# A change to a kernel

A Trainium2 kernel in Tile for eight cores. Each change is traced through the code before it is run; then its result is given, and at the end why.

## The inputs

From the reference program:

~~~python
kernel_name = 'mk_flamingo_gated_d1_seqx_r8_c1f298'
~~~

The reference program's inputs, by name, type and shape, before any split over the cores:

~~~text
x: bfloat16 [32, 64, 256]
ctx_2048: bfloat16 [32, 64, 256]
g_xattn: bfloat16 [1]
g_ffn: bfloat16 [1]
L0_xattn_Wq: bfloat16 [256, 256]
L0_xattn_bq: bfloat16 [256]
L0_xattn_Wkv: bfloat16 [256, 512]
L0_xattn_bkv: bfloat16 [512]
L0_xattn_Wp: bfloat16 [256, 256]
L0_xattn_bp: bfloat16 [256]
L0_ffn_router_weight: bfloat16 [8, 256]
L0_ffn_gate_up_proj: bfloat16 [8, 352, 256]
L0_ffn_down_proj: bfloat16 [8, 256, 176]
L0_ffn_sh_gate_w: bfloat16 [704, 256]
L0_ffn_sh_up_w: bfloat16 [704, 256]
L0_ffn_sh_down_w: bfloat16 [256, 704]
L0_ffn_shared_gate_w: bfloat16 [1, 256]
~~~

## The kernel

This version passes the check below.

~~~python
import numpy as np
import concourse.bass as bass
from concourse import mybir
from concourse.kernels.custom_comms.mesh import tile_mesh_allgather_device, tile_mesh_alltoall_device
AF = mybir.ActivationFunctionType
ALU = mybir.AluOpType
AX = mybir.AxisListType
ENG = mybir.EngineType
F32 = mybir.dt.float32
F16 = mybir.dt.float16
BF = mybir.dt.bfloat16
GROUPS = [list(range(8))]
CORE = ("core_a", "core_b", "hbm")
MAGIC = 12582912.0
NT = 16
LEAD = 7
def input_shard_spec():
    return {
        "L0_xattn_Wq": (None, CORE),
        "L0_xattn_bq": (CORE,),
    }
def kernel(tc, ins, outs):
    nc = tc.nc
    x = ins["x"][:, :, :].rearrange("b s d -> (b s) d")
    ctx = ins["ctx_2048"][:, :, :].rearrange("b s d -> (b s) d")
    out = outs[0][:, :, :].rearrange("b s d -> (b s) d")
    Wq, bq = ins["L0_xattn_Wq"], ins["L0_xattn_bq"]
    Wkv, bkv = ins["L0_xattn_Wkv"], ins["L0_xattn_bkv"]
    Wp, bp = ins["L0_xattn_Wp"], ins["L0_xattn_bp"]
    rw, gup, dwn = ins["L0_ffn_router_weight"], ins["L0_ffn_gate_up_proj"], ins["L0_ffn_down_proj"]
    sg, su, sd = ins["L0_ffn_sh_gate_w"], ins["L0_ffn_sh_up_w"], ins["L0_ffn_sh_down_w"]
    sgw = ins["L0_ffn_shared_gate_w"]
    pid = nc.partition_id()
    cst_np = np.zeros((128, 291), np.float32)
    cst_np[:, 0:128] = np.eye(128)
    for h in range(2):
        for d in range(16):
            cst_np[h * 16 + d, 128 + h * 32 + d] = 1.0
            cst_np[h * 32 + d, 257 + h * 16 + d] = 1.0
        cst_np[64 + h * 32, 289 + h] = 1.0
    cst_np[64:, 256] = 255.0
    cst_d = nc.inline_tensor(cst_np, name="cst_c")
    ind_np = np.zeros((128, 2176), np.float16)
    for f in range(2112):
        ind_np[min(f // 176, 8), f] = 1.0
    ind_d = nc.inline_tensor(ind_np, name="ind_c")
    dd = nc.dram_tensor("down_cols", [256, 2176], BF)
    with (
        tc.sbuf_pool(name="const", bufs=1) as cp,
        tc.sbuf_pool(name="work", bufs=2) as wp,
        tc.sbuf_pool(name="epool", bufs=11) as ep,
        tc.psum_pool(name="ps1", bufs=2) as ps1,
        tc.psum_pool(name="ps2", bufs=3) as ps2,
        tc.psum_pool(name="ps3", bufs=1) as ps3,
    ):
        ctxT = cp.tile([128, 2, 2048], BF, name="ctxT")
        xT = cp.tile([128, 2, 2048], BF, name="xT")
        sqT = cp.tile([128, 2, 2048], BF, name="sqT")
        wkv = cp.tile([128, 2, 64], BF, name="wkv")
        bkv_s = cp.tile([128, 64], BF, name="bkv_s")
        wq = cp.tile([128, 2, 32], BF, name="wq")
        cst = cp.tile([128, 291], F32, name="cst")
        bqb = cp.tile([128, 32], BF, name="bqb")
        gts = cp.tile([128, 2], BF, name="gts")
        bpb = cp.tile([128, 256], BF, name="bpb")
        wps = cp.tile([128, 2, 256], BF, name="wps")
        rws = cp.tile([9, 256], BF, name="rws")
        xown = cp.tile([128, 2, 256], BF, name="xown")
        wgT = cp.tile([128, 2, 2112], BF, name="wgT")
        wuT = cp.tile([128, 2, 2112], BF, name="wuT")
        dT = cp.tile([128, 17, 256], BF, name="dT")
        ind = cp.tile([128, 17, 128], F16, name="ind")
        ident = cst[:, 0:128]
        nc.vector.memset(bkv_s[:], 0.0)
        def tr(eng, dst, src, r0, r1):
            eng.dma_start_transpose(out=dst[:, :, r0:r1], in_=src[r0:r1, :])
        tbl = cp.tile([1, 1], F32, name="tbl")
        tbl2 = cp.tile([1, 1], F32, name="tbl2")
        nc.vector.memset(tbl[:], 0.0)
        xh = cp.tile([128, 2, 256], BF, name="xh")
        tr(nc.sync, ctxT, ctx, 0, 512)
        with nc.allow_non_contiguous_dma(reason="column slices of the kv weights"):
            for p in range(2):
                nc.scalar.dma_start(
                    out=wkv[:, :, p * 32 : p * 32 + 32],
                    in_=Wkv[:, bass.ds(pid * 32 + p * 256, 32)].rearrange("(k p) n -> p k n", p=128),
                )
            nc.scalar.dma_start(
                out=bkv_s[0:1, :],
                in_=bkv[:].rearrange("(p n) -> p n", p=2)[:, bass.ds(pid * 32, 32)].unsqueeze(0),
            )
        nc.scalar.activation(tbl[:], tbl[:], AF.Sqrt)
        nc.gpsimd.dma_start(out=wq[:], in_=Wq[:, :].rearrange("(k p) n -> p k n", p=128))
        nc.gpsimd.dma_start(out=xh[:], in_=x[0:256, :].rearrange("(t p) d -> p t d", p=128))
        nc.gpsimd.dma_start(out=cst[:], in_=cst_d[:, :])
        nc.gpsimd.dma_start(out=bqb[:], in_=bq[:].partition_broadcast(128))
        tr(nc.sync, xT, x, 0, 256)
        tr(nc.sync, ctxT, ctx, 512, 1024)
        tr(nc.sync, ctxT, ctx, 1024, 1536)
        tr(nc.sync, ctxT, ctx, 1536, 2048)
        tr(nc.sync, xT, x, 256, 1024)
        tr(nc.sync, xT, x, 1024, 2048)
        nc.sync.dma_start(out=gts[:, 0:1], in_=ins["g_xattn"][:].partition_broadcast(128))
        nc.sync.dma_start(out=gts[:, 1:2], in_=ins["g_ffn"][:].partition_broadcast(128))
        nc.sync.dma_start(out=rws[0:8, :], in_=rw[:, :])
        nc.sync.dma_start(out=rws[8:9, :], in_=sgw[:, :])
        nc.sync.dma_start(out=bpb[:], in_=bp[:].partition_broadcast(128))
        nc.sync.dma_start(out=wps[:], in_=Wp[:, :].rearrange("(k p) n -> p k n", p=128))
        for g in range(2):
            nc.sync.dma_start(out=xown[:, g, :], in_=x[bass.ds(pid * 128 + g * 1024, 128), :])
        nc.sync.dma_start(
            out=dd[:, 0:1408].rearrange("h (e i) -> h e i", e=8), in_=dwn[:, :, :].rearrange("e h i -> h e i")
        )
        nc.sync.dma_start(out=dd[:, 1408:2112], in_=sd[:, :])
        nc.sync.dma_start(out=dd[:, 2112:2176], in_=sd[:, 0:64])
        for e in range(8):
            nc.sync.dma_start_transpose(out=wgT[:, :, e * 176 : (e + 1) * 176], in_=gup[e, 0:176, :])
            nc.sync.dma_start_transpose(out=wuT[:, :, e * 176 : (e + 1) * 176], in_=gup[e, 176:352, :])
        nc.sync.dma_start_transpose(out=wgT[:, :, 1408:2112], in_=sg[:, :])
        nc.sync.dma_start_transpose(out=wuT[:, :, 1408:2112], in_=su[:, :])
        nc.sync.dma_start_transpose(out=dT[:], in_=dd[:, :])
        nc.sync.dma_start(out=ind[:], in_=ind_d[:, :].rearrange("e (c r) -> e c r", r=128))
        zer = cp.tile([128, 512], BF, name="zer")
        nc.vector.memset(zer[:], 0.0)
        sel0 = cp.tile([128, 128], BF, name="sel0")
        nc.vector.memset(sel0[:], 0.0)
        nc.vector.memset(sel0[0:1, :], 1.0)
        ones32 = cp.tile([32, 128], F32, name="ones32")
        nc.vector.memset(ones32[:], 1.0)
        o256 = cp.tile([128, 128], BF, name="o256")
        nc.vector.memset(o256[:], 1.0 / 256.0)
        n1024 = cp.tile([128, 128], F16, name="n1024")
        nc.vector.memset(n1024[:], -1024.0)
        ident16 = cp.tile([128, 128], F16, name="ident16")
        one16 = cp.tile([128, 1], BF, name="one16")
        nc.vector.memset(one16[:], 1.0 / 256.0)
        mhalf = cp.tile([128, NT], F32, name="mhalf")
        nc.vector.memset(mhalf[:], -0.5)
        Kn = cp.tile([128, NT, 2, 64], BF, name="Kn")
        Qn = cp.tile([128, NT, 2, 64], BF, name="Qn")
        nc.gpsimd.memset(Kn[:, :, :, 50:64], 0.0)
        nc.gpsimd.memset(Kn[:, :, :, 48:50], 1.0)
        nc.gpsimd.memset(Qn[:, :, :, 48:64], 0.0)
        Vst = cp.tile([128, NT, 128], F16, name="Vst")
        nc.gpsimd.memset(Vst[:, :, 64:128], 1.0)
        for h in range(2):
            nc.gpsimd.memset(Vst[:, :, h * 32 + 16 : h * 32 + 32], 0.0)
        identb = cp.tile([128, 128], BF, name="identb")
        bq4 = cp.tile([128, 32], F32, name="bq4")
        wc = cp.tile([128, 2, 32], F32, name="wc")
        wch = cp.tile([128, 2, 2, 33], BF, name="wch")
        cms = cp.tile([128, 32], F32, name="cms")
        nc.vector.memset(wch[:, 0, :, 32:33], 1.0 / 256.0)
        nc.vector.memset(wch[:, 1, :, 32:33], 0.0)
        KT = cp.tile([128, 2048], BF, name="KT")
        ks = cp.tile([128, NT, 64], F32, name="ks")
        rs = cp.tile([128, NT], F32, name="rs")
        qs = cp.tile([128, NT, 34], F32, name="qs")
        QT = cp.tile([128, 36, 128], BF, name="QT")
        svc = cp.tile([128, 1], F32, name="svc")
        gat = cp.tile([128, 34], F32, name="gat")
        vsum = cp.tile([128, 64], F16, name="vsum")
        tg = cp.tile([128, 2], F32, name="tg")
        rwT = cp.tile([128, 2, 9], F32, name="rwT")
        osend = [cp.tile([128, 8, 18], F32, name=f"osend{g}") for g in range(2)]
        orecv = [cp.tile([128, 8, 18], F32, name=f"orecv{g}") for g in range(2)]
        def quant(src, dst, n, order, name, te):
            sh = [128, n, 2, 16]
            lo_at, hi2_at = (16, 32) if order == "k" else (32, 16)
            am, sc, ri = (cp.tile([128, n, 2], F32, name=f"{v}{name}") for v in ("am", "sc", "ri"))
            qi, qh = (cp.tile(sh, F32, name=f"{v}{name}") for v in ("qi", "qh"))
            nc.vector.tensor_reduce(am[:], src, AX.X, ALU.max, apply_absolute_value=True)
            yield
            nc.vector.tensor_scalar(sc[:], am[:], 1.0 / 127.0, 1e-8, ALU.mult, ALU.max)
            yield
            nc.vector.reciprocal(ri[:], sc[:])
            yield
            te.tensor_tensor(qi[:], src, ri[:].unsqueeze(3).to_broadcast(sh), ALU.mult)
            yield
            nc.vector.tensor_scalar(qi[:], qi[:], MAGIC, MAGIC + 127.0, ALU.add, ALU.min)
            yield
            nc.vector.tensor_scalar(qi[:], qi[:], MAGIC - 127.0, MAGIC, ALU.max, ALU.subtract)
            yield
            hi = dst[:, :, :, 0:16]
            scb = sc[:].unsqueeze(3).to_broadcast(sh)
            if te is nc.vector:
                nc.vector.tensor_tensor(hi, qi[:], scb, ALU.mult)
            te.tensor_tensor(qh[:], qi[:], scb, ALU.mult)
            yield
            if te is not nc.vector:
                nc.scalar.copy(hi, qh[:])
                yield
            te.tensor_tensor(dst[:, :, :, lo_at : lo_at + 16], qh[:], hi, ALU.subtract)
            nc.scalar.copy(dst[:, :, :, hi2_at : hi2_at + 16], hi)
            yield
        def run(*gens, steps=None):
            gens = list(gens)
            n = 0
            while gens and (steps is None or n < steps):
                for g in list(gens):
                    try:
                        next(g)
                    except StopIteration:
                        gens.remove(g)
                n += 1
        V = {}
        def k_proj(q):
            pool, tag = (ps1, "s1") if q < 2 else (ps2, "s2")
            kv = pool.tile([128, 4, 64], F32, tag=tag, name="kvp")
            for j in range(4):
                t = q * 4 + j
                for k in range(2):
                    nc.tensor.matmul(
                        kv[:, j, :], ctxT[:, k, t * 128 : (t + 1) * 128], wkv[:, k, :], start=(k == 0), stop=False
                    )
                nc.tensor.matmul(kv[:, j, :], sel0[:], bkv_s[:], start=False, stop=True)
            nc.scalar.copy(ks[:, q * 4 : q * 4 + 4, :], kv[:])
        def k_quant(q):
            src = ks[:, q * 4 : q * 4 + 4, 0:32].rearrange("p t (h d) -> p t h d", h=2)
            return quant(src, Kn[:, q * 4 : q * 4 + 4, :, :], 4, "k", f"k{q}", nc.vector)
        def k_trans(q):
            tp = ps2.tile([128, 512], BF, tag="s2", name="ktp")
            for j in range(4):
                nc.tensor.transpose(
                    tp[:, j * 128 : (j + 1) * 128], Kn[:, q * 4 + j, :, :].rearrange("p h c -> p (h c)"), identb[:]
                )
            nc.scalar.copy(KT[:, q * 512 : (q + 1) * 512], tp[:])
        def squares(t0, n):
            c = slice(t0 * 128, (t0 + n) * 128)
            if t0 == 2:
                nc.gpsimd.tensor_tensor(sqT[:, :, c], xT[:, :, c], xT[:, :, c], ALU.mult)
            else:
                nc.scalar.activation(sqT[:, :, c], xT[:, :, c], AF.Square)
        def q_proj(t0, n, j0=0, j1=None):
            j1 = n if j1 is None else j1
            if j0 == 0:
                V["qp"] = ps2.tile([128, n, 34], F32, tag="s2", name="qp")
            qp = V["qp"]
            for j in range(j0, j1):
                c = slice((t0 + j) * 128, (t0 + j + 1) * 128)
                for k in range(2):
                    for s in range(2):
                        nc.tensor.matmul(
                            qp[:, j, 0:33],
                            xT[:, k, c],
                            wch[:, s, k, :],
                            start=(k == 0 and s == 0),
                            stop=(k == 1 and s == 1),
                        )
            for j in range(j0, j1):
                c = slice((t0 + j) * 128, (t0 + j + 1) * 128)
                for k in range(2):
                    nc.tensor.matmul(qp[:, j, 33:34], sqT[:, k, c], one16[:], start=(k == 0), stop=(k == 1))
            if j1 == n:
                nc.scalar.copy(qs[:, t0 : t0 + n, :], qp[:])
        def q_norm(t0, n):
            te = nc.gpsimd
            sl = slice(t0, t0 + n)
            m2 = cp.tile([128, n], F32, name=f"m2{t0}")
            v = cp.tile([128, n], F32, name=f"v{t0}")
            mean = qs[:, sl, 32]
            te.tensor_tensor(m2[:], mean, mean, ALU.mult)
            te.tensor_tensor(v[:], qs[:, sl, 33], m2[:], ALU.subtract)
            te.tensor_scalar(v[:], v[:], 0.0, 1e-5, ALU.max, ALU.add)
            nc.scalar.activation(m2[:], v[:], AF.Sqrt)
            yield
            nc.vector.reciprocal(rs[:, sl], m2[:])
            q = cp.tile([128, n, 32], F32, name=f"qn{t0}")
            te.tensor_tensor(q[:], qs[:, sl, 0:32], rs[:, sl].unsqueeze(2).to_broadcast([128, n, 32]), ALU.mult)
            te.tensor_tensor(q[:], q[:], bq4[:].unsqueeze(1).to_broadcast([128, n, 32]), ALU.add)
            yield
            src = q[:].rearrange("p t (h d) -> p t h d", h=2)
            yield from quant(src, Qn[:, sl, :, :], n, "q", f"q{t0}", te)
        def q_stats():
            st = cp.tile([128, 2, 6], F32, name="qst")
            mv = cp.tile([128, 2, 2], F32, name="qmv")
            nc.vector.bn_stats(st[:, 0, :], xh[:, 0, :])
            yield
            nc.vector.bn_stats(st[:, 1, :], xh[:, 1, :])
            yield
            for j in range(2):
                nc.vector.bn_aggr(mv[:, j, :], st[:, j, :])
            yield
            ve = cp.tile([128, 2], F32, name="qve")
            nc.vector.tensor_scalar(ve[:], mv[:, :, 1], 1e-5, None, ALU.add)
            nc.gpsimd.tensor_tensor(rs[:, 0:2], ve[:], mhalf[:, 0:2], ALU.pow)
            yield
        def q_weights(cm):
            nc.vector.tensor_copy(cms[:], cm[:])
            yield
            nc.vector.tensor_tensor(wc[:], wq[:], cms[:].unsqueeze(1).to_broadcast([128, 2, 32]), ALU.subtract)
            yield
            nc.vector.tensor_scalar(wc[:], wc[:], 0.25, None, ALU.mult)
            yield
            nc.vector.tensor_copy(wch[:, 0, :, 0:32], wc[:])
            yield
            nc.vector.tensor_tensor(wch[:, 1, :, 0:32], wc[:], wch[:, 0, :, 0:32], ALU.subtract)
            yield
        def q_first():
            qp = ps2.tile([128, 2, 32], F32, tag="s2", name="qp0")
            for j in range(2):
                c = slice(j * 128, (j + 1) * 128)
                for k in range(2):
                    for w in range(2):
                        nc.tensor.matmul(
                            qp[:, j, :],
                            xT[:, k, c],
                            wch[:, w, k, 0:32],
                            start=(k == 0 and w == 0),
                            stop=(k == 1 and w == 1),
                        )
            q = cp.tile([128, 2, 32], F32, name="qn0")
            V["q0"] = (qp, q)
        def q_first_quant():
            qp, q = V["q0"]
            for j in range(2):
                nc.vector.scalar_tensor_tensor(q[:, j, :], qp[:, j, :], rs[:, j : j + 1], bq4[:], ALU.mult, ALU.add)
            yield
            src = q[:].rearrange("p t (h d) -> p t h d", h=2)
            yield from quant(src, Qn[:, 0:2, :, :], 2, "q", "q0", nc.vector)
        def q_trans(t0, n):
            tp = ps2.tile([128, n * 128], BF, tag="s2", name="qtp")
            for j in range(n):
                nc.tensor.transpose(
                    tp[:, j * 128 : (j + 1) * 128], Qn[:, t0 + j, :, :].rearrange("p h c -> p (h c)"), identb[:]
                )
            nc.scalar.copy(
                QT[:].rearrange("p (s two) q -> p s two q", two=2)[:, t0 : t0 + n, 1, :],
                tp[:].rearrange("p (s q) -> p s q", q=128),
            )
        def v_scale(part):
            if part == 0:
                V["vam"] = vam = cp.tile([128, 32], F32, name="vam")
                nc.vector.tensor_reduce(
                    vam[:], ks[:, :, 32:64].rearrange("p t c -> p c t"), AX.X, ALU.max, apply_absolute_value=True
                )
                return
            vam = V["vam"]
            vp = ps3.tile([128, 512], F32, tag="acc", name="vp")
            nc.tensor.transpose(vp[0:32, 0:128], vam[:], ident)
            V["vp"] = vp
        def v_scales():
            V["sv"] = sv = cp.tile([32, 1], F32, name="sv")
            rv = cp.tile([32, 1], F32, name="rv")
            V["dg"] = dg = cp.tile([32, 32], F32, name="dg")
            nc.vector.tensor_reduce(sv[:], V["vp"][0:32, 0:128], AX.X, ALU.max)
            yield
            nc.vector.tensor_scalar(sv[:], sv[:], 1.0 / 127.0, 1e-8, ALU.mult, ALU.max)
            yield
            nc.vector.reciprocal(rv[:], sv[:])
            yield
            nc.vector.tensor_scalar(dg[:], cst[0:32, 0:32], rv[:], None, ALU.mult)
            yield
        def v_bcast():
            vp2 = ps3.tile([128, 512], F32, tag="acc", name="vp2")
            nc.tensor.matmul(vp2[:, 0:32], ones32[:], V["dg"][:], start=True, stop=True)
            nc.tensor.matmul(vp2[:, 32:33], cst[0:32, 128:256], V["sv"][:], start=True, stop=True)
            V["rvb"] = rvb = cp.tile([128, 33], F32, name="rvb")
            nc.scalar.copy(rvb[:], vp2[:, 0:33])
        def v_scaled():
            rvb = V["rvb"]
            vq = cp.tile([128, NT, 32], F32, name="vq")
            nc.gpsimd.tensor_tensor(
                vq[:], ks[:, :, 32:64], rvb[:, 0:32].unsqueeze(1).to_broadcast([128, NT, 32]), ALU.mult
            )
            nc.gpsimd.tensor_tensor(svc[:, 0:1], rvb[:, 32:33], cst[:, 256:257], ALU.add)
            nc.gpsimd.tensor_tensor(gat[:], cst[:, 257:291], svc[:].to_broadcast([128, 34]), ALU.mult)
            V["vq"] = vq
        def v_round():
            vq = V["vq"]
            nc.vector.tensor_scalar(vq[:], vq[:], MAGIC, MAGIC + 127.0, ALU.add, ALU.min)
            yield
            for h in range(2):
                nc.vector.tensor_scalar(
                    Vst[:, :, h * 32 : h * 32 + 16],
                    vq[:, :, h * 16 : h * 16 + 16],
                    MAGIC - 127.0,
                    MAGIC,
                    ALU.max,
                    ALU.subtract,
                )
            yield
        def v_sum():
            vsp = ps3.tile([128, 512], F32, tag="acc", name="vsp")
            for t in range(NT):
                nc.tensor.matmul(vsp[:, 0:64], ident16[:], Vst[:, t, 0:64], start=(t == 0), stop=(t == NT - 1))
            nc.scalar.copy(vsum[:], vsp[:, 0:64])
        mp, nm, Et, Rt, acc, accs = {}, {}, {}, {}, {}, {}
        S1 = {}
        def scores(i):
            t, kc = i // 4, i % 4
            S1[i] = s = ps1.tile([128, 2, 512], F32, tag="s1", name="s1")
            for _ in range(1 if 8 <= i < 15 else 0):
                for h in range(2):
                    r = slice(64 * h, 64 * h + 64)
                    nc.tensor.matmul(s[:, h, :], zer[r, 0:128], zer[r, :], start=True, stop=True)
            for h in range(2):
                nc.tensor.matmul(
                    s[:, h, :],
                    QT[64 * h : 64 * h + 64, 2 * t + 1, :],
                    KT[64 * h : 64 * h + 64, kc * 512 : (kc + 1) * 512],
                    start=True,
                    stop=True,
                )
        def row_max(i):
            t, kc = i // 4, i % 4
            if kc == 0:
                mp[t] = wp.tile([128, 4, 2], F32, name="mp")
            nc.vector.tensor_reduce(mp[t][:, kc, :], S1[i][:], AX.X, ALU.max)
            if kc == 3:
                nm[t] = wp.tile([128, 2], F32, name="nm")
                nc.vector.tensor_reduce(nm[t][:], mp[t][:].rearrange("p k h -> p h k"), AX.X, ALU.max, negate=True)
        def neg_max(t):
            eng = nc.vector if t == NT - 1 else nc.gpsimd
            eng.tensor_copy(Qn[:, t, :, 48:49], nm[t][:].unsqueeze(2))
            eng.tensor_tensor(Qn[:, t, :, 49:50], nm[t][:].unsqueeze(2), Qn[:, t, :, 48:49], ALU.subtract)
        def q2_trans(t):
            n = 2 if 2 <= t < NT - 2 else 1
            if t < 2:
                tp = ps3.tile([128, 2, 128], BF, tag="acc", name="q2p")
            else:
                if t == 2:
                    V["bank"] = ps3.tile([128, 512], F32, tag="acc", name="bank")
                tp = V["bank"][:, 256:384].bitcast(BF).rearrange("p (n q) -> p n q", n=2)
            for i in range(n):
                nc.tensor.transpose(tp[:, i, :], Qn[:, t + 2 * i, :, :].rearrange("p h c -> p (h c)"), identb[:])
            nc.scalar.copy(QT[:, 2 * t + 4 : 2 * t + 4 + n, :], tp[:, 0:n, :])
        def heat(n):
            w = [ps2.tile([128, 512], F32, tag="s2", name="heat") for _ in range(2)]
            for _ in range(n):
                for h in range(2):
                    r = slice(64 * h, 64 * h + 64)
                    nc.tensor.matmul(w[h][:], zer[r, 0:128], zer[r, :], start=True, stop=True)
        def scores_t(j, hold=False):
            tj, kj = j // 4, j % 4
            Et[j] = ep.tile([128, 2, 4, 128], F16, name="E")
            if j >= 58 and j % 2 == 0:
                s1 = ps1.tile([128, 2, 4, 128], F32, tag="s1", name="s1t")
                s2 = [s1[:, h, :, :] for h in range(2)]
            else:
                s2 = [ps2.tile([128, 4, 128], F32, tag="s2", name="s2") for _ in range(2)]
            for a in range(4):
                kt = kj * 4 + a
                for h in range(2):
                    nc.tensor.matmul(
                        s2[h][:, a, :],
                        KT[64 * h : 64 * h + 64, kt * 128 : (kt + 1) * 128],
                        QT[64 * h : 64 * h + 64, 2 * tj + 4, :],
                        start=True,
                        stop=True,
                    )
            for h in range(2):
                nc.scalar.activation(Et[j][:, h, :, :], s2[h] if j >= 58 and j % 2 == 0 else s2[h][:], AF.Exp)
            if not hold:
                round_t(j)
        def round_t(j):
            Rt[j] = ep.tile([128, 2, 4, 128], F16, name="R")
            eng = nc.vector if j >= 57 else nc.gpsimd
            eng.tensor_scalar(
                Rt[j][:].rearrange("p h a q -> p (h a q)"),
                Et[j][:].rearrange("p h a q -> p (h a q)"),
                255.0,
                1024.0,
                ALU.mult,
                ALU.add,
            )
        def units(js):
            return [(j, a) for j in js for a in range(4)]
        def values(js, us=None):
            for j, a in us or units(js):
                tj, kt = j // 4, (j % 4) * 4 + a
                if kt == 0:
                    acc[tj] = V["bank"][:, 128 * (tj % 2) : 128 * (tj % 2) + 128]
                    for m in range(2):
                        nc.tensor.matmul(
                            acc[tj][32 * m : 32 * m + 32, :],
                            vsum[:, 32 * m : 32 * m + 32],
                            n1024[:],
                            start=True,
                            stop=False,
                            skip_group_check=True,
                        )
                for m in range(4):
                    src = (Rt if m < 2 else Et)[j][:, m % 2, a, :]
                    nc.tensor.matmul(
                        acc[tj][32 * m : 32 * m + 32, :],
                        Vst[:, kt, 32 * m : 32 * m + 32],
                        src,
                        start=(kt == 0 and m >= 2),
                        stop=(kt == NT - 1),
                        skip_group_check=True,
                    )
        def drain(t):
            accs[t] = wp.tile([128, 128], F32, name="accs")
            (nc.scalar.copy if t < 12 or t == 14 else nc.vector.tensor_copy)(accs[t][:], acc[t])
        def out_trans(t):
            op = V["bank"][:, 384:418] if t < 12 else ps2.tile([128, 34], F32, tag="s2", name="op")[:]
            nc.tensor.matmul(op, accs[t][:], gat[:], start=True, stop=True)
            accs[t] = op
        def out_send(t):
            op = accs[t]
            o = osend[t // 8]
            copy = nc.scalar.copy if t < 12 or t == 14 else nc.vector.tensor_copy
            copy(o[:, t % 8, 0:16].bitcast(BF), op[:, 0:32])
            copy(o[:, t % 8, 16:18], op[:, 32:34])
        def exchange(g):
            tile_mesh_alltoall_device(tc, orecv[g][:], osend[g][:], replica_groups=GROUPS)
        F = [{}, {}]
        cbT = cp.tile([128, 128], F16, name="cbT")
        nc.gpsimd.memset(cbT[:], 0.0)
        def fps(g):
            return ps1 if g == 0 else ps2
        def ftag(g):
            return "s1" if g == 0 else "s2"
        def warm(g, n):
            if "z" not in F[g]:
                F[g]["z"] = ps3.tile([128, 256], F32, tag="acc", name="z")
                nc.tensor.matmul(F[g]["z"][:], zer[:, 0:128], zer[:, 0:256], start=True, stop=False)
                n -= 1
            for _ in range(n):
                nc.tensor.matmul(F[g]["z"][:], zer[:, 0:128], zer[:, 0:256], start=False, stop=False)
        def f_bias(g):
            F[g]["xb"] = xb = cp.tile([128, 256], F32, name=f"xb{g}")
            nc.vector.scalar_tensor_tensor(xb[:], bpb[:], tg[:, 0:1], xown[:, g, :], ALU.mult, ALU.add)
        def f_onorm(g):
            rz = wp.tile([128, 8, 2], F32, name="rz")
            F[g]["on"] = on = wp.tile([128, 8, 32], BF, name="on")
            nc.vector.reciprocal(rz[:], orecv[g][:, :, 16:18])
            nc.vector.tensor_tensor(
                on[:].rearrange("p r (h d) -> p r h d", h=2),
                orecv[g][:, :, 0:16].bitcast(BF).rearrange("p r (h d) -> p r h d", h=2),
                rz[:].unsqueeze(3).to_broadcast([128, 8, 2, 16]),
                ALU.mult,
            )
        def f_proj(g):
            on = F[g]["on"]
            tp = ps2.tile([128, 2, 128], BF, tag="s2", name="otp")
            for k in range(2):
                nc.tensor.transpose(tp[:, k, :], on[:].rearrange("p r c -> p (r c)")[:, k * 128 : (k + 1) * 128], identb[:])
            oT = wp.tile([128, 2, 128], BF, name="oT")
            (nc.scalar.copy if g == 0 else nc.vector.tensor_copy)(oT[:], tp[:])
            F[g]["oT"] = oT
        def f_wp(g):
            oT = F[g]["oT"]
            y = ps2.tile([128, 256], F32, tag="s2", name="y")
            for k in range(2):
                nc.tensor.matmul(y[:], oT[:, k, :], wps[:, k, :], start=(k == 0), stop=(k == 1))
            if g == 0:
                ys = cp.tile([128, 256], F32, name="ys")
                nc.scalar.copy(ys[:], y[:])
                y = ys
            F[g]["y"] = y
        def f_resid(g):
            F[g]["x1"] = x1 = cp.tile([128, 256], F32, name=f"x1{g}")
            nc.vector.scalar_tensor_tensor(x1[:], F[g]["y"][:], tg[:, 0:1], F[g]["xb"][:], ALU.mult, ALU.add)
            st2 = wp.tile([128, 6], F32, name="st2")
            F[g]["mv2"] = mv2 = wp.tile([128, 2], F32, name="mv2")
            nc.vector.bn_stats(st2[:], x1[:])
            nc.vector.bn_aggr(mv2[:], st2[:])
            F[g]["rstd"] = rstd = wp.tile([128, 1], F32, name="rstd")
            ve = wp.tile([128, 1], F32, name="ve")
            nc.vector.tensor_scalar(ve[:], mv2[:, 1:2], 1e-5, None, ALU.add)
            nc.gpsimd.tensor_tensor(rstd[:], ve[:], mhalf[:, 0:1], ALU.pow)
        def f_norm(g):
            F[g]["xcb"] = xcb = wp.tile([128, 256], BF, name="xcb")
            F[g]["xc"] = xc = wp.tile([128, 256], F32, name="xc")
            for o in (xcb, xc):
                (nc.gpsimd if g == 0 and o is xc else nc.vector).tensor_scalar(o[:], F[g]["x1"][:], F[g]["mv2"][:, 0:1], F[g]["rstd"][:], ALU.subtract, ALU.mult)
        def f_xt(g):
            if g == 0:
                xb = ps1.tile([128, 2, 128], BF, tag="s1", name="xbp")
            else:
                xb = ps2.tile([128, 2, 128], BF, tag="s2", name="xbp")
            for k in range(2):
                nc.tensor.transpose(xb[:, k, :], F[g]["xcb"][:, k * 128 : (k + 1) * 128], identb[:])
            F[g]["xnT"] = xnT = cp.tile([128, 2, 128], BF, name=f"xnT{g}")
            nc.scalar.copy(xnT[:], xb[:])
        def f_xft(g):
            xp = fps(g).tile([128, 2, 128], F32, tag=ftag(g), name="xp")
            for k in range(2):
                nc.tensor.transpose(xp[:, k, :], F[g]["xc"][:, k * 128 : (k + 1) * 128], ident)
            F[g]["xf"] = xf = wp.tile([128, 2, 128], F32, name="xf")
            (nc.scalar.copy if g == 0 else nc.vector.tensor_copy)(xf[:], xp[:])
        def f_route(g):
            xf = F[g]["xf"]
            lg = fps(g).tile([128, 9], F32, tag=ftag(g), name="lg")
            for k in range(2):
                nc.tensor.matmul(lg[:], xf[:, k, :], rwT[:, k, :], start=(k == 0), stop=(k == 1))
            F[g]["ls"] = ls = wp.tile([128, 9], F32, name="ls")
            nc.vector.tensor_copy(ls[:], lg[:])
            F[g]["m8"] = m8 = wp.tile([128, 8], F32, name="m8")
            nc.vector.max(m8[:], ls[:, 0:8])
            td2 = wp.tile([128, 2], F32, name="td2")
            nc.vector.tensor_tensor(td2[:, 0:1], m8[:, 0:1], m8[:, 1:2], ALU.subtract)
            nc.vector.tensor_copy(td2[:, 1:2], ls[:, 8:9])
            F[g]["td2"] = td2
        def f_tanh(g):
            td2 = F[g]["td2"]
            F[g]["th"] = th = wp.tile([128, 2], F32, name="th")
            nc.scalar.activation(th[:], td2[:], AF.Tanh, scale=0.5)
        def f_combine(g):
            ls, m8, th = F[g]["ls"], F[g]["m8"], F[g]["th"]
            eng = nc.gpsimd if g else nc.vector
            u2 = wp.tile([128, 1], F32, name="u2")
            eng.tensor_scalar(u2[:], th[:, 0:1], -0.5, 0.5, ALU.mult, ALU.add)
            F[g]["cb"] = cb = cp.tile([128, 9], F32, name=f"cb{g}")
            c2 = wp.tile([128, 8], F32, name="c2")
            eng.tensor_scalar(cb[:, 0:8], ls[:, 0:8], m8[:, 1:2], u2[:], ALU.is_ge, ALU.mult)
            eng.tensor_scalar(c2[:], ls[:, 0:8], m8[:, 0:1], th[:, 0:1], ALU.is_ge, ALU.mult)
            eng.tensor_tensor(cb[:, 0:8], cb[:, 0:8], c2[:], ALU.add)
            eng.tensor_scalar(cb[:, 8:9], th[:, 1:2], 0.5, 0.5, ALU.mult, ALU.add)
        def chunks(b):
            return range(4 * b, min(4 * b + 4, 17))
        def rows(c):
            return 128 if c < 16 else 64
        def f_cbt(g):
            tp = fps(g).tile([9, 128], F32, tag=ftag(g), name="cbp")
            nc.tensor.transpose(tp[:], F[g]["cb"][:], ident)
            nc.vector.tensor_copy(cbT[0:9, :], tp[:])
            F[g]["cbS"] = cp.tile([128, 17, 128], F16, name="cbS")
        def f_cbs(g, b, copy):
            p = ps2.tile([128, 4, 128], F32, tag="s2", name="cbb")
            cs = chunks(b)
            pr = rows(cs[0])
            for i, c in enumerate(cs):
                nc.tensor.matmul(p[0:pr, i, :], ind[:, c, 0:pr], cbT[:], start=True, stop=True)
            copy(F[g]["cbS"][0:pr, cs[0] : cs[-1] + 1, :], p[0:pr, 0 : len(cs), :])
        def f_gates(g, b, n=4):
            if g == 0 and b == 2:
                G = [ps2.tile([128, 4, 128], F32, tag="s2", name="G2") for _ in range(2)]
            else:
                G2 = ps1.tile([128, 2, 4, 128], F32, tag="s1", name="G")
                G = [G2[:, u, :, :] for u in range(2)]
            F[g]["G", b] = G
            f_gates2(g, b, chunks(b)[:n])
        def f_gates2(g, b, cs):
            G = F[g]["G", b]
            for c in cs:
                i = c - 4 * b
                pr = rows(c)
                for u, w in ((0, wgT), (1, wuT)):
                    for k in range(2):
                        nc.tensor.matmul(
                            G[u][0:pr, i, :],
                            w[:, k, c * 128 : c * 128 + pr],
                            F[g]["xnT"][:, k, :],
                            start=(k == 0),
                            stop=(k == 1),
                        )
        def f_act(g, b):
            G, cs = F[g]["G", b], chunks(b)
            n, pr = len(cs), rows(cs[0])
            sl = wp.tile([128, 4, 128], F32, name="sl")
            nc.scalar.activation(sl[0:pr, 0:n, :], G[0][0:pr, 0:n, :], AF.Silu)
            F[g]["h1", b] = h1 = cp.tile([128, 4, 128], BF, name=f"h1{b}")
            nc.vector.tensor_tensor(h1[0:pr, 0:n, :], sl[0:pr, 0:n, :], G[1][0:pr, 0:n, :], ALU.mult)
        def f_comb(g, b):
            cs = chunks(b)
            n, pr = len(cs), rows(cs[0])
            F[g]["hT", b] = hT = cp.tile([128, 4, 128], BF, name=f"hT{b}")
            nc.vector.tensor_tensor(
                hT[0:pr, 0:n, :], F[g]["h1", b][0:pr, 0:n, :], F[g]["cbS"][0:pr, cs[0] : cs[-1] + 1, :], ALU.mult
            )
        def f_down(g, b):
            first = "z" not in F[g]
            if first:
                F[g]["z"] = ps3.tile([128, 256], F32, tag="acc", name="z")
            for i, c in enumerate(chunks(b)):
                pr = rows(c)
                nc.tensor.matmul(
                    F[g]["z"][:], F[g]["hT", b][0:pr, i, :], dT[0:pr, c, :], start=first and c == 0, stop=(c == 16)
                )
        def f_out(g):
            F[g]["fo"] = fo = cp.tile([128, 256], BF, name=f"fo{g}")
            nc.vector.scalar_tensor_tensor(fo[:], F[g]["z"][:], tg[:, 1:2], F[g]["x1"][:], ALU.mult, ALU.add)
        def f_store(g):
            fa = cp.tile([128, 8, 256], BF, name=f"fa{g}")
            tile_mesh_allgather_device(tc, fa[:], F[g]["fo"][:], "R p f -> S p R f", replica_groups=GROUPS)
            nc.sync.dma_start(
                out=out[g * 1024 : (g + 1) * 1024, :].rearrange("(r p) d -> p r d", p=128), in_=fa[:]
            )
        with tc.manual_schedule(engines={ENG.PE, ENG.Activation, ENG.DVE, ENG.Pool}):
            wz = ps2.tile([128, 512], F32, tag="s2", name="wz")
            for _ in range(8):
                nc.tensor.matmul(wz[:], zer[:, 0:128], zer[:], start=True, stop=True)
            cm = ps3.tile([128, 32], F32, tag="acc", name="cm")
            for k in range(2):
                nc.tensor.matmul(cm[:], o256[:], wq[:, k, :], start=(k == 0), stop=(k == 1))
            run(q_weights(cm), q_stats())
            nc.gpsimd.tensor_copy(identb[:], ident)
            nc.gpsimd.tensor_copy(ident16[:], ident)
            nc.vector.tensor_scalar(bq4[:], bqb[:], 0.25, None, ALU.mult)
            kq = [k_quant(q) for q in range(4)]
            k_proj(0)
            q_first()
            k_proj(1)
            k_proj(2)
            qq0 = q_first_quant()
            run(kq[0], steps=2)
            run(kq[0], qq0)
            k_trans(0)
            q_trans(0, 2)
            k_proj(3)
            scores(0)
            squares(2, 6)
            run(kq[1], kq[2])
            k_trans(1)
            scores(1)
            k_trans(2)
            q_proj(2, 6)
            row_max(0)
            run(kq[3], steps=5)
            qq1 = q_norm(2, 6)
            run(qq1, steps=1)
            row_max(1)
            scores(2)
            run(kq[3])
            k_trans(3)
            heat(2)
            squares(8, 8)
            run(qq1, steps=1)
            row_max(2)
            scores(3)
            run(qq1, steps=4)
            row_max(3)
            pv_at, drain_at, op_at = {}, {}, {}
            for t in range(NT):
                p = {13: 66, 14: 69, 15: 71}.get(t, 4 * t + 15)
                u = units(range(4 * t, 4 * t + 4))
                cuts = (0, 6, 12, 16) if t < 13 else (0, 8, 16)
                for n in range(len(cuts) - 1):
                    pv_at[p + n] = u[cuts[n] : cuts[n + 1]]
                    if n:
                        del drain_at[p + n - 1]
                    drain_at[p + n] = t
                op_at[{12: 66, 13: 69, 14: 71, 15: 73}.get(t, p + 3)] = t
            q2_at = {4 * t + 5: t for t in range(1, NT - 1)}
            del q2_at[13]
            q2_at[14] = 2
            q2_at[65] = 15
            for i in range(4, 70):
                if i < 16:
                    scores(i)
                if i in (4, 5):
                    q_proj(8, 8, 4 * i - 16, 4 * i - 12)
                if i % 4 == 0 and i <= 64:
                    neg_max((i - 4) // 4)
                if i < 64:
                    row_max(i)
                if i == 4:
                    run(qq1, steps=4)
                    v_scale(0)
                if i == 5:
                    heat(2)
                    v_scale(1)
                    vs = v_scales()
                    run(qq1)
                    heat(2)
                if 5 <= i < 8:
                    run(vs, steps=1)
                if i == 6:
                    q2_trans(0)
                    q_trans(2, 2)
                    qq2 = q_norm(8, 8)
                    run(qq2, steps=1)
                    nc.scalar.activation(tg[:], gts[:], AF.Tanh)
                    heat(1)
                if i == 9:
                    v_bcast()
                    v_scaled()
                    vr = v_round()
                if LEAD < i <= LEAD + 8 or i - LEAD - 1 >= 57:
                    round_t(i - LEAD - 1)
                if 10 <= i < 12:
                    run(vr, steps=1)
                if i == 13:
                    v_sum()
                if 6 <= i < 20:
                    run(qq2, steps={7: 1, 8: 1, 9: 1, 10: 2, 13: 1, 14: 1, 18: 1}.get(i, 0))
                if i == 7:
                    run(vs, steps=1)
                if i in (21, 25):
                    run(qq2, steps=1)
                if i == 40:
                    rp = ps2.tile([128, 2, 16], BF, tag="s2", name="rp")
                    for k in range(2):
                        nc.tensor.transpose(rp[:, k, 0:9], rws[:, k * 128 : (k + 1) * 128], identb[0:9, 0:9])
                    nc.scalar.copy(rwT[:], rp[:, :, 0:9])
                if 0 <= i - LEAD < 64:
                    scores_t(i - LEAD, hold=i - LEAD < 8 or i - LEAD >= 57)
                if 16 <= i + 1 < 64:
                    scores(i + 1)
                if i in pv_at:
                    values(None, pv_at[i])
                if i == 65:
                    drain(12)
                    f_xft(0)
                if i in q2_at:
                    q2_trans(q2_at[i])
                if i in drain_at and i != 65:
                    drain(drain_at[i])
                if i in op_at:
                    out_trans(op_at[i])
                    out_send(op_at[i])
                    if op_at[i] % 8 == 7:
                        exchange(op_at[i] // 8)
                if i == 53:
                    f_onorm(0)
                if i == 55:
                    f_proj(0)
                    f_bias(0)
                if i == 56:
                    f_wp(0)
                if i == 57:
                    f_resid(0)
                if i == 60:
                    f_norm(0)
                if i == 64:
                    f_xt(0)
                if i == 66:
                    f_route(0)
                if i == 67:
                    f_tanh(0)
                if i == 68:
                    f_combine(0)
            scores_t(63, hold=True)
            round_t(62)
            values([58, 59])
            f_cbt(0)
            values([60, 61])
            values([62])
            drain(14)
            round_t(63)
            out_trans(14)
            out_send(14)
            values([63])
            nc.scalar.activation(tbl2[:], tbl[:], AF.Silu)
            drain(15)
            f_cbs(0, 0, nc.scalar.copy)
            out_trans(15)
            out_send(15)
            exchange(1)
            f_bias(1)
            f_gates(0, 0)
            f_gates(0, 1)
            f_act(0, 0)
            f_cbs(0, 1, nc.scalar.copy)
            f_gates(0, 2)
            f_onorm(1)
            f_comb(0, 0)
            f_proj(1)
            f_act(0, 1)
            f_wp(1)
            f_gates(0, 3)
            f_resid(1)
            f_act(0, 2)
            f_cbs(0, 2, nc.scalar.copy)
            f_gates(0, 4)
            f_cbs(0, 3, nc.scalar.copy)
            f_down(0, 0)
            f_cbs(0, 4, nc.scalar.copy)
            f_norm(1)
            f_comb(0, 1)
            f_xt(1)
            f_xft(1)
            f_act(0, 3)
            f_act(0, 4)
            f_down(0, 1)
            f_comb(0, 2)
            f_gates(1, 0, 2)
            f_route(1)
            f_gates2(1, 0, [2, 3])
            f_act(1, 0)
            f_tanh(1)
            f_combine(1)
            f_comb(0, 3)
            f_comb(0, 4)
            f_gates(1, 1)
            f_act(1, 1)
            f_down(0, 2)
            f_down(0, 3)
            f_down(0, 4)
            f_cbt(1)
            f_gates(1, 2)
            f_cbs(1, 0, nc.scalar.copy)
            f_act(1, 2)
            f_cbs(1, 1, nc.scalar.copy)
            f_out(0)
            f_store(0)
            f_comb(1, 0)
            f_cbs(1, 2, nc.scalar.copy)
            f_gates(1, 3)
            f_comb(1, 1)
            f_act(1, 3)
            f_cbs(1, 3, nc.scalar.copy)
            f_gates(1, 4)
            f_comb(1, 2)
            f_down(1, 0)
            f_act(1, 4)
            f_cbs(1, 4, nc.vector.tensor_copy)
            f_down(1, 1)
            f_comb(1, 3)
            f_down(1, 2)
            f_comb(1, 4)
            f_down(1, 3)
            f_down(1, 4)
            f_out(1)
            f_store(1)
~~~

## The check

Each version is built for the chip and then run in the instruction-level simulator with its race detector on. The run must end, and the outputs must be finite and agree with the reference within bounds. A version can fail by a data race, a semaphore race, a deadlock, NaN or inf, wrong values, a read of memory that it has not written, or a refusal by the build. The simulator fills memory that was never written with NaN and refuses most reads of bytes that still belong to an earlier tile. Tile gives a tile its slot at its first write; tiles of one tag take their slots in the order in which the code first writes them, while other ready work may be reordered; a deadlock over slots is found when the kernel is built.

## Change 1, to the kernel above

~~~diff
--- before.py
+++ after.py
@@ -434,11 +434,7 @@
         def scores_t(j, hold=False):
             tj, kj = j // 4, j % 4
             Et[j] = ep.tile([128, 2, 4, 128], F16, name="E")
-            if j >= 58 and j % 2 == 0:
-                s1 = ps1.tile([128, 2, 4, 128], F32, tag="s1", name="s1t")
-                s2 = [s1[:, h, :, :] for h in range(2)]
-            else:
-                s2 = [ps2.tile([128, 4, 128], F32, tag="s2", name="s2") for _ in range(2)]
+            s2 = [ps2.tile([128, 4, 128], F32, tag="s2", name="s2") for _ in range(2)]
             for a in range(4):
                 kt = kj * 4 + a
                 for h in range(2):
@@ -450,7 +446,7 @@
                         stop=True,
                     )
             for h in range(2):
-                nc.scalar.activation(Et[j][:, h, :, :], s2[h] if j >= 58 and j % 2 == 0 else s2[h][:], AF.Exp)
+                nc.scalar.activation(Et[j][:, h, :, :], s2[h][:], AF.Exp)
             if not hold:
                 round_t(j)
         def round_t(j):
@@ -583,11 +579,11 @@
             (nc.scalar.copy if g == 0 else nc.vector.tensor_copy)(xf[:], xp[:])
         def f_route(g):
             xf = F[g]["xf"]
-            lg = fps(g).tile([128, 9], F32, tag=ftag(g), name="lg")
+            lg = ps2.tile([128, 9], F32, tag="s2", name="lg")[:] if g else V["bank"][:, 418:427]
             for k in range(2):
-                nc.tensor.matmul(lg[:], xf[:, k, :], rwT[:, k, :], start=(k == 0), stop=(k == 1))
+                nc.tensor.matmul(lg, xf[:, k, :], rwT[:, k, :], start=(k == 0), stop=(k == 1))
             F[g]["ls"] = ls = wp.tile([128, 9], F32, name="ls")
-            nc.vector.tensor_copy(ls[:], lg[:])
+            nc.vector.tensor_copy(ls[:], lg)
             F[g]["m8"] = m8 = wp.tile([128, 8], F32, name="m8")
             nc.vector.max(m8[:], ls[:, 0:8])
             td2 = wp.tile([128, 2], F32, name="td2")
@@ -614,7 +610,7 @@
         def rows(c):
             return 128 if c < 16 else 64
         def f_cbt(g):
-            tp = fps(g).tile([9, 128], F32, tag=ftag(g), name="cbp")
+            tp = ps2.tile([9, 128], F32, tag="s2", name="cbp")
             nc.tensor.transpose(tp[:], F[g]["cb"][:], ident)
             nc.vector.tensor_copy(cbT[0:9, :], tp[:])
             F[g]["cbS"] = cp.tile([128, 17, 128], F16, name="cbS")
@@ -823,6 +819,14 @@
                     f_tanh(0)
                 if i == 68:
                     f_combine(0)
+                if i == 66:
+                    f_gates(0, 0, 2)
+                if i == 67:
+                    f_gates2(0, 0, [2, 3])
+                if i == 68:
+                    f_gates(0, 1, 2)
+                if i == 69:
+                    f_gates2(0, 1, [6, 7])
             scores_t(63, hold=True)
             round_t(62)
             values([58, 59])
@@ -841,43 +845,41 @@
             out_send(15)
             exchange(1)
             f_bias(1)
-            f_gates(0, 0)
-            f_gates(0, 1)
+            f_gates(0, 2)
             f_act(0, 0)
             f_cbs(0, 1, nc.scalar.copy)
-            f_gates(0, 2)
+            f_act(0, 1)
+            f_gates(0, 3)
+            f_comb(0, 0)
             f_onorm(1)
-            f_comb(0, 0)
+            f_act(0, 2)
+            f_down(0, 0)
             f_proj(1)
-            f_act(0, 1)
+            f_gates(0, 4)
             f_wp(1)
-            f_gates(0, 3)
+            f_comb(0, 1)
             f_resid(1)
-            f_act(0, 2)
+            f_act(0, 3)
             f_cbs(0, 2, nc.scalar.copy)
-            f_gates(0, 4)
+            f_down(0, 1)
             f_cbs(0, 3, nc.scalar.copy)
-            f_down(0, 0)
-            f_cbs(0, 4, nc.scalar.copy)
             f_norm(1)
-            f_comb(0, 1)
             f_xt(1)
             f_xft(1)
-            f_act(0, 3)
             f_act(0, 4)
-            f_down(0, 1)
+            f_gates(1, 0, 2)
             f_comb(0, 2)
-            f_gates(1, 0, 2)
             f_route(1)
-            f_gates2(1, 0, [2, 3])
-            f_act(1, 0)
+            f_cbs(0, 4, nc.scalar.copy)
             f_tanh(1)
             f_combine(1)
+            f_gates2(1, 0, [2, 3])
             f_comb(0, 3)
             f_comb(0, 4)
+            f_down(0, 2)
+            f_act(1, 0)
             f_gates(1, 1)
             f_act(1, 1)
-            f_down(0, 2)
             f_down(0, 3)
             f_down(0, 4)
             f_cbt(1)
~~~

### Trace

1. Hunks in order.
 - (a) `scores_t`: the even steps from 58 leave ps1 "s1" for two ps2 "s2" tiles; the Exp operand is always `s2[h][:]`.
 - (b) `f_route(0)`: `lg` moves from a ps1 tile to `V["bank"][:, 418:427]`, inside the single ps3 bank; for g=1 it stays a ps2 tile.
 - (c) `f_cbt`: the transpose output of g=0 moves to ps2 "s2".
 - (d) The loop gains `f_gates(0, 0, 2)` at i=66, `f_gates2(0, 0, [2, 3])` at 67, `f_gates(0, 1, 2)` at 68 and `f_gates2(0, 1, [6, 7])` at 69: two "s1" tiles live past the loop.
 - (e) The tail is reordered: gates, act, comb, cbs and down of g=0 and the start of g=1.

2. Hunk (a). ps1 is 2 slots of 2 banks, ps2 is 3 banks, ps3 is 1: eight in all. Can `scores_t` get two s2 tiles at every step from 58 to 63? Each tile is freed by its own Exp, which sits on ACT right after the matmuls. At i=66, `scores_t(59)` takes two, then `out_trans(12)` takes one, freed by `out_send(12)` in the same trip. At i=69, `scores_t(62)` and then `out_trans(13)` do the same. No s2 tile stays open across trips there. The shape `[128,4,128]` F32 is 2048 bytes, one bank. The Exp operand is an AP in both cases. No fault.

3. Hunk (b), shape and legality. Columns 418 to 426 are below 512, and past 384:418, which `out_trans` uses for t < 12. Columns 256:384 belong to `q2_trans`. Nothing overlaps by address. `lg` is an AP, so `nc.tensor.matmul(lg, ...)` and `nc.vector.tensor_copy(ls[:], lg)` are legal PSUM output and input. `xf` was written at i=65 by `f_xft(0)` and `rwT` at i=40.

4. Hunk (b), written bits. The k=0 matmul has `start=(k == 0)`, so start=True, and writes `lg` on 128 partitions. The PSUM page of the Trainium skill says that such a first matmul clears the bits of the whole 2 KiB bank on every quadrant it writes, here all four. The question is whether an accumulation in `bank` is open at that moment. The accumulators are `acc[tj] = V["bank"][:, 128 * (tj % 2) : ...]`, the same bank.

5. How the older users of the bank stay safe, with numbers. For t=5, p = 35: values run at i=35, 36, 37; `out_trans(5)` runs at i=38; t=6 opens at i=39. `q2_trans` runs at i=4t+5 from t=3 on, for example 37 for t=8, and `values` comes before it in the trip, so t=5 has had its last unit, 16 of 16. For t=12, p=63: i=63, 64, 65, and `q2_at[65]` runs after the values of that trip. So each start=True inside the bank falls between two groups.

6. The same count for t=13. `p = {13: 66, ...}` and cuts are `(0, 8, 16)`. `pv_at[66]` = units 0..7, that is j=52 and 53; `pv_at[67]` = units 8..15, j=54 and 55. In the trip i=66, `if i in pv_at: values(None, pv_at[i])` stands above `if i == 66: f_route(0)`. PE queue order:
 - i=66: start matmuls `vsum` x `n1024` for m=0,1; kt=0..7 for m=0..3 into bank columns 128:256.
 - i=66, later: `f_route(0)`, k=0, start=True, 128 partitions, columns 418:427; k=1 accumulates.
 - i=67: kt=8..15 for m=0..3, `start=(kt == 0 and m >= 2)` = False.
 The group of t=13 is half done when its bits are cleared.

7. Could anything reorder these? The block is under `tc.manual_schedule` with ENG.PE in the list, and the skill's TensorE page states that matmuls start and complete in program order. Tile's address dependencies do not touch the bits and would not move `f_route`. The route matmuls stay between kt=7 and kt=8.

8. The effect. At kt=8 each of the four quadrants finds bits clear in columns 128:256 and overwrites, then sets them; kt=9..15 add. The sum of keys 0..1023 is lost for all four m, and the `-1024 * vsum` correction, added at kt=0 for m=0,1, is lost too. `Rt` holds 255*E + 1024, so the numerator keeps an uncorrected 1024 times the sum of V over keys 1024..2047, while the denominator (m=2,3) keeps only its second half. `drain(13)` copies this to `accs[13]`. All numbers are finite. The denominator stays a sum of non-negative exponentials; it could be tiny but is multiplied through `gat`, to which 255 + scale terms were added only for selected rows. Magnitudes stay finite unless all second-half exponentials underflow in F16, which is unlikely over 1024 keys.

9. Does the value reach the output? `out_trans(13)` uses `accs[13]`, `out_send(13)` writes `osend[1][:, 5, :]`, `exchange(1)` sends it, and `f_onorm(1)`, `f_proj(1)`, `f_wp(1)` and `f_resid(1)` use it, scaled by tanh of `g_xattn`. The core that receives slice 5 of every sender gets wrong rows for its second 128 tokens. Whether the group check objects is not visible: the `values` matmuls carry `skip_group_check=True`, the route matmuls do not, and the printed lines do not show how the two mix.

10. Hunk (b), concurrent access. DVE reads `lg` while PE wants i=67 values in the same bank. Tile serializes same-bank pairs of two engines, so there is no collision.

11. Hunks (c) and (d). The "s1" slots: `xbp` is freed by the ACT copy at i=64, `xp` by the copy at i=65. `G` for b=0 is first written at 66, for b=1 at 68. Nothing else now asks for s1 until `f_gates(0, 3)`, since the s1t tiles, `lg` and `cbp` have left. `f_gates(0, 0, 2)` takes chunks 0,1 and `f_gates2` takes 2,3; then 4,5 and 6,7: all eight written once. `xnT` comes from i=64. `cbp` in s2 is freed by the DVE copy; the input `cb` of its transpose is from i=68. It closes.

12. Hunk (e). `f_gates(0, 2)` takes two s2 slots and `f_cbs(0, 1)` uses the third, before `f_act(0, 2)` frees the pair; `f_proj(1)` comes after that. `f_gates(0, 3)` follows `f_act(0, 0)`, and `f_gates(0, 4)` follows `f_act(0, 1)`; `f_gates(1, 0, 2)` follows `f_act(0, 3)`. Each `f_comb(0, b)` follows its act and cbs: 0, 1, 2, then 3 and 4 after `f_cbs(0, 4)`. `f_down(0, 0)` first writes `z` after `drain(15)`, the last use of `bank`, and every later down follows its comb. `h10` is rewritten by `f_act(1, 0)` after `f_comb(0, 0)`. No cycle appears.

13. Weighing. Slots, operands and tail order hold. The route matmul at i=66 clears the written bits under the open t=13 group on every schedule, which loses half a sum and its bias correction. A complaint about groups is the smaller possibility. The forecast is finite, wrong attention for tile 13 and so wrong outputs.

Verdict before the run: it gives wrong values (chance of passing: 4 in 100).

### Result

The version produced NaN or inf.

~~~text
concourse.bass_interp.WorkerFailure: Worker process crashed during simulation: 6 (exit code 1)
Worker 6 raised bass_rust.NonfiniteError: rz_3316 has 11056 nonfinite elements, 33.740234375%
~~~

## Trying a fix

Steps 6 and 8 found the cleared t=13 group. `rz` read broadcast holds 32768 elements; 11056/16 = 691 reciprocals are nonfinite, likely second-half denominators that underflow to zero. Tile 13 belongs to core 5. Route after that trip's values at i=67, before t=14 opens at 69.

~~~diff
--- before.py
+++ after.py
@@ -814,5 +814,5 @@
                 if i == 64:
                     f_xt(0)
-                if i == 66:
+                if i == 67:
                     f_route(0)
                 if i == 67:
~~~

At i=67 the last eight units of t=13 precede `f_route(0)`, and t=14 opens only at i=69, so its start=True clears no open group. `f_tanh(0)` still follows in the same trip and `f_combine(0)` one trip later. `lg` keeps columns 418:427, and no slot count changes. The remaining risk is that the reordered tail hides a separate fault; none shows in the code. Chance of passing: 86 in 100.

The patched version passed the check.

The pass confirms that `f_route(0)` at i=67, behind that trip's `values`, clears no open group; it was not run on a chip. The patch cures the fault and keeps `lg` in `bank`. It gives up the trip between `f_route(0)` and `f_tanh(0)`, now both at i=67. The underflow remains unproven, and no run tested the tail's reorder alone.

## Why change 1 failed

The deciding rule is on the Trainium skill's PSUM page: a first matmul clears the written bits of its whole 2 KiB bank on every quadrant it writes. Before the change `lg` had a ps1 tile, so it cleared nothing in `bank`.

On a chip this does harm too: the PSUM page measured the same clearing on trn2, with wrong numbers and no error. Not run on a chip.

The trace in hindsight. Steps 4 to 7 reached the cause. Step 8 went wrong: "Magnitudes stay finite unless all second-half exponentials underflow in F16, which is unlikely over 1024 keys." It never sized the scores. Step 13's forecast of finite values and the verdict rest on it.

`Et` is F16 and holds exp(score − row maximum), so a gap above about 17.3 rounds to 0. The maximum came from `row_max` over all 2048 keys, so a row can lose its only large term. The draw of the weights is not printed, but the exposure was visible: a lost half under an unguarded `nc.vector.reciprocal(rz[:], orecv[g][:, :, 16:18])`.

The same step was vague about the denominator's factor. Rows 64 and 96 of `gat` carry 255, since the scale term of `cst[0:32, 128:256]` is zero there. The denominator is 255 times the sum of E, with no floor.

Step 9's receiver of slice 5 matches worker 6.

To carry over. When a matmul with start=True moves into a PSUM bank that holds accumulators, check for an open group in the same quadrants. If the lost partial sum feeds a reciprocal, ask whether the remainder can be exactly zero in the stored dtype before forecasting finite values.
